# A change to a kernel

A Trainium2 kernel in raw Bass. Each change is traced through the code before it is run; then its result is given, and at the end why.

## The inputs

From the reference program:

~~~python
kernel_name = 'mk_adj_resnorm_d4_adj_64_d46c98'
~~~

The reference program's inputs, by name, type and shape:

~~~text
x: float32 [3327, 64]
adj: float32 [3327, 3327]
L0_gnn_W: float32 [64, 128]
L1_gnn_weight: float32 [64, 64]
L1_gnn_bias: float32 [64]
L2_gnn_W: float32 [128, 64]
L2_gnn_b: float32 [64]
L3_gnn_weight: float32 [64, 64]
L3_gnn_bias: float32 [64]
~~~

## The kernel

This version passes the check below. Parts that the changes do not touch are left out, as marked.

~~~python
import concourse.bass as bass
from concourse import mybir
from contextlib import ExitStack
import numpy as np
P = 128
N = 3327
NT = (N + P - 1) // P
NPAD = NT * P
C = 64
CA = C + 1
CW = 4
W = CW * P
CHUNKS = [(t, min(CW, NT - t)) for t in range(0, NT, CW)]
NC = len(CHUNKS)
NQ = NT // 2
SPLIT = 3
MAX_NEIGH = 100
LN_EPS = 1e-5
MIN_NORM = 1e-15
TANH_CLIP = 1.0 - 1e-05
LN_FLOOR = 1e-18
OFF_ID, OFF_TRI = 0, P
(OFF_W0X, OFF_W0N, OFF_W2X, OFF_W2N, OFF_B1, OFF_B2, OFF_B3, OFF_W1, OFF_W3,
 NPAR) = (2 * P + i * C for i in range(10))
KG = C + 2
DVE_Q = (3, 7, 11)
POOL_Q = tuple(q for q in range(NQ) if q not in DVE_Q)
RING = 8
MK = 5
MR = 2 * MK
WR = 4
def adj_resnorm_program(nc, adjT, xin, xTin, params, out):
    f32, bf16 = mybir.dt.float32, mybir.dt.bfloat16
    u8, i16 = mybir.dt.uint8, mybir.dt.int16
    ALU, ACT, AX = mybir.AluOpType, mybir.ActivationFunctionType, mybir.AxisListType.X
    PAIRS = [(A, J, min(nt, J - I0 + 1), min(nt, J - I0)) for A, (I0, nt) in enumerate(CHUNKS) for J in range(I0, NT)]
    NP_ = len(PAIRS)
    FIRST = [min(k for k, p in enumerate(PAIRS) if p[0] == A) for A in range(NC)]
    LAST = [max(k for k, p in enumerate(PAIRS) if p[0] == A) for A in range(NC)]
    MIRRORS = [sum(1 for p in PAIRS[:k + 1] if p[3]) for k in range(NP_)]
    FLUSH = [(A, max(t, I0 + 1), min(t + CW, NT)) for A, (I0, _) in enumerate(CHUNKS) for t in range(I0, NT, CW)]
    FLUSH_AT = [max(k for k, p in enumerate(PAIRS) if p[0] == A and p[1] < hi) for A, lo, hi in FLUSH]
    FLUSH_OF = {(p[0], p[1]): min(f for f in range(len(FLUSH)) if FLUSH_AT[f] >= k) for k, p in enumerate(PAIRS)}
    SIDE = [(FLUSH_AT[f] + 4, 0, f) for f in range(len(FLUSH))]
    for A in range(NC):
        turns = (4, 5, 6, 8, 9, 10, 11) if A < NC - 3 else (4, 4, 5, 5, 5, 6, 7)
        SIDE += [(LAST[A] + turn, 1 + i, A) for i, turn in enumerate(turns)]
        if A + 1 < NC:
            SIDE += [(FIRST[A] + 1 + i, 8 + i, A + 1) for i in range(3)]
    SIDE.sort()
    LOOP = NP_ + 3
    def side_work(s, steps):
        for turn, step, c in SIDE:
            if step in steps and (turn == s or (s == LOOP - 1 and turn > s)):
                steps[step](c)
    LOADS = [("c", c, q) for c in range(NC) for q in range(NQ)]
# ... lines 57 to 61 left out
    for n, (kind, k, _) in enumerate(LOADS):
        count[n % RING] += 32 if kind == "p" and PAIRS[k][3] else 16
        ARRIVE.append(count[n % RING])
    HUSE = [("m", 0), ("m", 1)]
    for s in range(LOOP):
        if 0 <= s - 2 < NP_ and PAIRS[s - 2][3]:
            HUSE.append(("h", s - 2))
        side_work(s, {9: lambda A: HUSE.extend([("m", 2 * A), ("m", 2 * A + 1)])})
    HB = {use: 6 + i % 2 for i, use in enumerate(HUSE)}
    ctx = ExitStack()
    with ctx:
        def sb(name, shape, dt=f32):
            return ctx.enter_context(nc.sbuf_tensor(name, shape, dt))
        def sem(name):
            return ctx.enter_context(nc.semaphore(name))
        def wait(eng, s, v):
            if v > 0:
                eng.wait_ge(s, v)
        par = sb("par", [P, NPAR])
        XA = sb("XA", [P, NT, CA])
        XB = sb("XB", [P, NT, CA])
        w8 = sb("w8", [P, NT, NPAD], u8)
        ring = sb("ring", [P, RING, 2 * W])
        gramM = sb("gramM", [KG, NPAD])
        gramX = sb("gramX", [P, 2, 2, W])
        mirror = sb("mirror", [P, NPAD])
        scratch = sb("scratch", [P, 15, W])
        pb = sb("pb", [P, 2 * CW * C + 2 * CW * KG + CW * CA])
        tri = sb("tri", [P, P], bf16)
        neg = sb("neg", [P, P], bf16)
        s3 = (mirror[:, 0:NT * SPLIT * C // 2].bitcast(bf16)
              .rearrange("p (t s c) -> p t s c", s=SPLIT, c=C))
        small = sb("small", [P, 16, NT])
        cst = sb("cst", [P, 4])
        one = cst[:, 3:4]
        PS = ctx.enter_context(nc.psum_tensor("PS", [P, 8, W], f32))
        ident = par[:, OFF_ID:OFF_ID + P]
        b_all = lambda off, nt: par[:, off:off + C].unsqueeze(1).to_broadcast([P, nt, C])
        deg, dcl, rdeg0, rdeg2, x2, Bv, coef, Bc, n2, nrm, mean, var, std, rstd, sdot, Av = (
            small[:, i, :] for i in range(16))
        d2b = [scratch[:, i, :] for i in (0, 1)]
        rb = [scratch[:, i, :] for i in (2, 3, 4)]
        tb = d2b
        lpb = [scratch[:, i, :] for i in (5, 6)]
        lmb = [scratch[:, i, :] for i in (7, 8)]
        hb = [scratch[:, i, :] for i in (9, 10)]
        kdb = [scratch[:, i, :] for i in (11, 12)]
        ktb = [scratch[:, i, :] for i in (13, 14)]
        maskb = [scratch[:, i, :].bitcast(bf16).rearrange("p (j w) -> p j w", j=2) for i in (0, 1, 2, 11, 12)]
        runb = [scratch[:, (3, 4, 5, 6, 13)[i // 2], (i % 2) * W // 2:(i % 2 + 1) * W // 2].bitcast(bf16) for i in range(MR)]
        sum_pool = [gramX[:, i, :, :].rearrange("p a w -> p (a w)") for i in (0, 1)]
        sum_dve = [scratch[:, i:i + 2, :].rearrange("p a w -> p (a w)") for i in (7, 9)]
        WB = NT * P // 2
        wide = [scratch[:, :, :].rearrange("p a w -> p (a w)")[:, i * WB:(i + 1) * WB].bitcast(i16)
# ... lines 116 to 118 left out
        accT = mirror[:, NPAD - W:NPAD]
        yb = pb[:, 0:CW * C].rearrange("p (t c) -> p t c", c=C)
        sq = pb[:, CW * C:2 * CW * C].rearrange("p (t c) -> p t c", c=C)
        rf = pb[:, 2 * CW * C:2 * CW * C + 2 * CW * KG].rearrange("p (t a c) -> p t a c", a=2, c=KG)
        pv = pb[:, 2 * CW * C + 2 * CW * KG:].rearrange("p (t c) -> p t c", c=CA)
        sqall = scratch[:, :, :].rearrange("p a w -> p (a w)")[:, 0:NT * C].rearrange("p (t c) -> p t c", c=C)
        s_par, s_x, s_xTin, s_out = sem("s_par"), sem("s_x"), sem("s_xTin"), sem("s_out")
        s_ld = [sem(f"s_ld{i}") for i in range(RING)]
        s_cst = sem("s_cst")
        s_dve, s_act = sem("s_dve"), sem("s_act")
        s_mask, s_run, s_odd, s_w8, s_cnt, s_sumd, s_sump, s_sum, s_xT2, s_xT2c = (
            sem("s_" + n) for n in ("mask", "run", "odd", "w8", "cnt", "sumd", "sump", "sum", "xT2", "xT2c"))
        S_ = {st: {n: sem(f"{n}{st}") for n in ("grp", "accT", "z", "var", "std", "feat", "new", "xT", "xTc",
                                                 "sup")} for st in (0, 2)}
        s_d2, s_D, s_relu, s_v, s_r, s_a, s_l, s_L, s_h, s_hT, s_kd, s_kt, s_agg = (
            sem("q_" + n) for n in ("d2", "D", "relu", "v", "r", "a", "l", "L", "h", "hT", "kd", "kt", "agg"))
        s_mT, s_mc, s_rf, s_t, s_lv, s_go1, s_fl = (sem("q_" + n) for n in ("mT", "mc", "rf", "t", "lv", "go1", "fl"))
# ... lines 136 to 139 left out
        def bc(ap, nt, c=C):
            return ap.unsqueeze(2).to_broadcast([P, nt, c])
        slot = lambda n: ring[:, n % RING, :]
        WACT = [I for I in range(NT) if I % 3 == 2]
        WDVE = [I for I in range(NT) if I % 3 != 2]
        G3 = CHUNKS
        def summed(g):
            c, q = divmod(g, NQ)
            if q in POOL_Q:
                return s_sump, c * (len(POOL_Q) - 1) + max(POOL_Q.index(q), 1)
            return s_sumd, c * len(DVE_Q) + DVE_Q.index(q) + 1
# ... lines 151 to 188 left out
        def arrived(eng, n):
            wait(eng, s_ld[n % RING], ARRIVE[n])
        def tiles():
            for c in range(NC):
                for u in range(NT):
                    yield c * NT + u, c, u, NT - 1 - u
        @block.gpsimd
        def _(pool):
# ... lines 197 to 201 left out
            for c in range(NC):
# ... lines 203 to 208 left out
                for q in POOL_Q[1:]:
                    arrived(pool, c * NQ + q)
                    nc.gpsimd.tensor_tensor(sums, load(0) if q == 1 else sums, load(q), ALU.add).then_inc(s_sump, 1)
                    wait(pool, *summed(c * NQ + q))
            for s in range(NP_ + 3):
                k = s - 1
                if 0 <= k < NP_:
                    w = PAIRS[k][2] * P
                    wait(pool, s_l, k + 1)
                    nc.gpsimd.tensor_tensor(lpb[k % 2][:, 0:w], lpb[k % 2][:, 0:w], lmb[k % 2][:, 0:w],
                                       ALU.subtract).then_inc(s_L, 1)
                k = s - 2
                if 0 <= k < NP_:
                    w = PAIRS[k][2] * P
                    wait(pool, s_h, k + 1)
                    arrived(pool, L1_BASE + k)
                    wait(pool, s_agg, k - 1)
# ... lines 226 to 228 left out
        def _(dve):
            chain = [0]
            def link(ins):
                chain[0] += 1
                ins.then_inc(s_dve, 1)
                dve.wait_ge(s_dve, chain[0])
            v = nc.vector
            def centre(y, lo, hi):
                link(v.reduce_sum(mean[:, lo:hi], y, AX))
                link(v.tensor_scalar(mean[:, lo:hi], mean[:, lo:hi], 1.0 / C, None, ALU.mult))
                return v.tensor_tensor(y, y, bc(mean[:, lo:hi], hi - lo), ALU.subtract)
            def norm_first(y, s, lo, hi, done):
                link(centre(y, lo, hi))
                link(v.tensor_tensor(s, y, y, ALU.mult))
                v.reduce_sum(var[:, lo:hi], s, AX).then_inc(done, 1)
            def norm_last(y, dst, lo, hi):
                link(v.reciprocal(rstd[:, lo:hi], std[:, lo:hi]))
                return v.tensor_tensor(dst, y, bc(rstd[:, lo:hi], hi - lo), ALU.mult)
            def column_sums(c):
                w = 2 * CHUNKS[c][1] * P
                wait(dve, s_sumd, (c + 1) * len(DVE_Q))
                wait(dve, s_sump, (c + 1) * (len(POOL_Q) - 1))
                v.tensor_tensor(sum_dve[c % 2][:, 0:w], sum_dve[c % 2][:, 0:w], sum_pool[c % 2][:, 0:w], ALU.add).then_inc(s_sum, 1)
            def post_b(st, c):
                I0, nt = CHUNKS[c]
                hi = I0 + nt
                q = S_[st]
                X = XA[:, I0:hi, 0:C]
                y, s = yb[:, 0:nt, :], sq[:, 0:nt, :]
                z = PS[:, 6, 0:nt * 2 * C].rearrange("p (t a c) -> p t a c", a=2, c=C)
                wait(dve, q["z"], c + 1)
                if st == 0:
                    link(v.tensor_copy(deg[:, I0:hi], PS[:, 5, 0:nt]))
                    link(v.tensor_scalar(rdeg0[:, I0:hi], deg[:, I0:hi], 1.0, None, ALU.add))
                    link(v.tensor_scalar(rdeg2[:, I0:hi], rdeg0[:, I0:hi], 1.0, None, ALU.max))
                    link(v.reciprocal(rdeg0[:, I0:hi], rdeg0[:, I0:hi]))
                    link(v.reciprocal(rdeg2[:, I0:hi], rdeg2[:, I0:hi]))
                    link(v.tensor_tensor(y, z[:, :, 0, :], bc(rdeg0[:, I0:hi], nt), ALU.mult))
                    link(v.tensor_tensor(y, z[:, :, 1, :], y, ALU.add))
                    link(v.tensor_tensor(y, y, X, ALU.add))
                else:
                    link(v.tensor_tensor(y, z[:, :, 0, :], bc(rdeg2[:, I0:hi], nt), ALU.mult))
                    link(v.tensor_tensor(y, z[:, :, 1, :], y, ALU.add))
                    link(v.tensor_tensor(y, y, b_all(OFF_B2, nt), ALU.add))
                    link(v.tensor_scalar(y, y, 0.0, None, ALU.max))
                    link(v.tensor_tensor(s, y, y, ALU.mult))
                    v.reduce_sum(n2[:, I0:hi], s, AX).then_inc(s_n2, 1)
                    wait(dve, s_nrm, 1 + c + 1)
                    link(v.tensor_scalar(nrm[:, I0:hi], nrm[:, I0:hi], 1e-12, None, ALU.max))
                    link(v.reciprocal(nrm[:, I0:hi], nrm[:, I0:hi]))
                    link(v.tensor_tensor(y, y, bc(nrm[:, I0:hi], nt), ALU.mult))
                    link(v.tensor_tensor(y, y, X, ALU.add))
                centre(y, I0, hi).then_inc(q["var"], 1)
            def post_c(st, c):
                I0, nt = CHUNKS[c]
                hi = I0 + nt
                q = S_[st]
                y, s = yb[:, 0:nt, :], sq[:, 0:nt, :]
                new = XB[:, I0:hi, 0:C]
                wait(dve, q["std"], c + 1)
                norm_last(y, new, I0, hi).then_inc(q["feat"], 1)
            def support(c):
                I0, nt = CHUNKS[c]
                wait(dve, S_[2]["sup"], c + 1)
                z = PS[:, 4, 0:nt * C].rearrange("p (t c) -> p t c", c=C)
                y, s = yb[:, 0:nt, :], sq[:, 0:nt, :]
                sc = float(2 ** (127 - MAX_NEIGH))
                link(v.tensor_scalar(y, z, sc, None, ALU.mult))
                link(v.tensor_copy(s3[:, I0:I0 + nt, 0, :], y))
                link(v.tensor_tensor(s, y, s3[:, I0:I0 + nt, 0, :], ALU.subtract))
                link(v.tensor_copy(s3[:, I0:I0 + nt, 1, :], s))
                v.tensor_tensor(s3[:, I0:I0 + nt, 2, :], s, s3[:, I0:I0 + nt, 1, :],
                                ALU.subtract).then_inc(s_x1, 1)
            v.memset(rf[:, :, 0, C + 1:KG], 1.0)
            v.memset(mirror[C:2 * C, 0:P], 0.0)
            wait(dve, s_par, 16)
            v.tensor_copy(tri[:, :], par[:, OFF_TRI:OFF_TRI + P]).then_inc(s_cst, 1)
            def hooks(st, c, q):
                if c < 0:
                    return
                if q == 3 and st == 0:
                    column_sums(c)
                if q == 6:
                    post_b(st, c)
                if q == 8:
                    post_c(st, c)
                if q == 10 and st == 2:
                    support(c)
            def mask(g):
                if g >= NC * NQ:
                    return
                c, q = divmod(g, NQ)
                w = CHUNKS[c][1] * P
                arrived(dve, g)
                wait(dve, s_cnt, 2 * (g - MK) + 2)
                v.tensor_scalar(maskb[g % MK][:, :, 0:w],
                                slot(g).rearrange("p (j w) -> p j w", j=2)[:, :, 0:w],
                                0.0, None, ALU.not_equal).then_inc(s_mask, 1)
            NG = NC * NQ
# ... lines 328 to 357 left out
            wait(dve, S_[0]["new"], NC)
            link(v.tensor_scalar(dcl[:, :], deg[:, :], 1e-8, None, ALU.max))
            link(v.reciprocal(dcl[:, :], dcl[:, :]))
            link(v.tensor_scalar(Bv[:, :], x2[:, :], -1.0, 1.0, ALU.mult, ALU.add))
            link(v.tensor_scalar(coef[:, :], Bv[:, :], MIN_NORM, 0.5, ALU.max, ALU.mult))
            link(v.tensor_tensor(coef[:, :], coef[:, :], dcl[:, :], ALU.mult))
            v.tensor_tensor(Bc[:, :], Bv[:, :], coef[:, :], ALU.mult).then_inc(s_go1, 1)
            def gram_rows(A):
                I0, nt = CHUNKS[A]
                x2c = x2[:, I0:I0 + nt].unsqueeze(2)
                wait(dve, S_[0]["xT"], NC)
                wait(dve, s_mT, 2 * A)
                for a in (0, 1):
                    v.tensor_copy(rf[:, 0:nt, a, 0:C], XB[:, I0:I0 + nt, 0:C])
                    v.tensor_copy(rf[:, 0:nt, a, C + a:C + a + 1], x2c)
                    last = v.memset(rf[:, 0:nt, a, C + 1 - a:C + 2 - a], 1.0)
                last.then_inc(s_rf, 1)
            def flush(f):
                A, lo, hi = FLUSH[f]
                if lo >= hi:
                    return
                wait(dve, s_agg, FLUSH_AT[f] + 1)
                wait(dve, s_fl, f)
                src = PS[C:2 * C, 2 + f % 2, (lo % CW) * P:(lo % CW + hi - lo) * P]
                dst = mirror[C:2 * C, lo * P:hi * P]
                if A == 0:
                    v.tensor_copy(dst, src).then_inc(s_fl, 1)
                else:
                    v.tensor_tensor(dst, src, dst, ALU.add).then_inc(s_fl, 1)
            def aggregate(A):
                lo, nt = CHUNKS[A]
                hi = lo + nt
                X = XB[:, lo:hi, 0:C]
                rows = PS[:, A % 2, 0:nt * P].rearrange("p (t a c) -> p t a c", a=2, c=C)
                V, U = pv[:, 0:nt, 0:C], pv[:, 0:nt, C:CA]
# ... lines 393 to 405 left out
            def tangent(A):
                lo, nt = CHUNKS[A]
                hi = lo + nt
                z = PS[:, A % 2, 0:nt * C].rearrange("p (t c) -> p t c", c=C)
                wait(dve, s_pz, A + 1)
                link(v.tensor_tensor(XA[:, lo:hi, 0:C], z, b_all(OFF_B1, nt), ALU.add))
                link(v.tensor_tensor(yb[:, 0:nt, :], XA[:, lo:hi, 0:C], XA[:, lo:hi, 0:C], ALU.mult))
                link(v.reduce_sum(n2[:, lo:hi], yb[:, 0:nt, :], AX))
                v.memset(sdot[:, lo:hi], 0.0).then_inc(s_pzr, 1)
            steps = {0: flush, 3: aggregate, 7: tangent, 8: gram_rows}
            gram_rows(0)
            for s in range(LOOP):
                k = s - 1
                if 0 <= k < NP_:
                    w = PAIRS[k][2] * P
                    wait(dve, s_r, k + 1)
                    v.tensor_tensor(tb[k % 2][:, 0:w], d2b[k % 2][:, 0:w], rb[k % 3][:, 0:w], ALU.mult).then_inc(s_t, 1)
                    wait(dve, s_t, k + 1)
                    v.tensor_scalar(tb[k % 2][:, 0:w], tb[k % 2][:, 0:w], TANH_CLIP, None, ALU.min).then_inc(s_a, 1)
                k = s
                if k < NP_:
                    w = PAIRS[k][2] * P
                    wait(dve, s_D, k + 1)
                    wait(dve, s_relu, k + 1)
                    v.scalar_tensor_tensor(rb[k % 3][:, 0:w], PS[:, 4, 0:w], MIN_NORM, d2b[k % 2][:, 0:w],
                                           ALU.max, ALU.mult).then_inc(s_v, 1)
                k = s - 2
                if 0 <= k < NP_:
                    w = PAIRS[k][2] * P
                    wait(dve, s_L, k + 1)
                    wait(dve, s_kd, k - 1)
                    wait(dve, s_hT, MIRRORS[k - 2] if k >= 2 else 0)
                    v.tensor_tensor(hb[k % 2][:, 0:w], lpb[k % 2][:, 0:w], rb[k % 3][:, 0:w], ALU.mult).then_inc(s_h, 1)
                k = s - 3
                if 0 <= k < NP_ and PAIRS[k][3]:
                    wm = PAIRS[k][3] * P
                    wait(dve, s_hT, MIRRORS[k])
# ... lines 443 to 447 left out
            Y = XA[:, :, 0:C]
# ... lines 449 to 460 left out
            def widen(I):
                wait(dve, s_l3, I - WR + 1)
                v.tensor_scalar(wide[I % WR], w8[:, :, I * P:(I + 1) * P], float(P), None,
                                ALU.mult).then_inc(s_wdv, 1)
# ... lines 465 to 489 left out
        def _(act):
            a = nc.scalar
            def copy_accT(st, c):
                nt = CHUNKS[c][1]
                wait(act, S_[st]["grp"], (c + 1) * NQ)
                wait(act, S_[st]["z"], c)
                a.copy(accT[:, 0:nt * P], PS[:, c % 2, 0:nt * P]).then_inc(S_[st]["accT"], 1)
            def deviation(lo, hi, ready, n, done):
                wait(act, ready, n)
                a.activation(std[:, lo:hi], var[:, lo:hi], ACT.Sqrt, bias=cst[:, 0:1], scale=1.0 / C).then_inc(done, 1)
            act_chain = [0]
            def link(ins):
                act_chain[0] += 1
                ins.then_inc(s_act, 1)
                act.wait_ge(s_act, act_chain[0])
            def squares(y, dst, lo, hi):
                for i in range(hi - lo):
                    last = a.activation(sq[:, i, :], y[:, i, :], ACT.Square, accum_out=dst[:, lo + i:lo + i + 1])
                link(last)
            def norm_std(st, c):
                I0, nt = CHUNKS[c]
                if st == 2:
                    wait(act, s_n2, c + 1)
                    a.activation(nrm[:, I0:I0 + nt], n2[:, I0:I0 + nt], ACT.Sqrt).then_inc(s_nrm, 1)
                wait(act, S_[st]["var"], c + 1)
                squares(yb, var, I0, I0 + nt)
                deviation(I0, I0 + nt, S_[st]["var"], c + 1, S_[st]["std"])
            def features(c):
                I0, nt = CHUNKS[c]
                hi = I0 + nt
                wait(act, S_[0]["feat"], c + 1)
                squares(XB[:, I0:hi, 0:C], x2, I0, hi)
                wait(act, S_[0]["xT"], c)
                a.activation(XB[:, I0:hi, C:CA], x2[:, I0:hi].unsqueeze(2), ACT.Identity, bias=1.0)
                a.copy(rf[:, 0:nt, 0, C:C + 1], x2[:, I0:hi].unsqueeze(2))
                a.mul(rf[:, 0:nt, 0, 0:C], XB[:, I0:hi, 0:C], -2.0).then_inc(S_[0]["new"], 1)
            def copy_xT(st, c):
                I0, nt = CHUNKS[c]
                wait(act, S_[st]["xT"], c + 1)
                rows = KG if st == 0 else C
                a.copy(gramM[0:rows, I0 * P:(I0 + nt) * P], PS[0:rows, 7, 0:nt * P]).then_inc(S_[st]["xTc"], 1)
            def hooks(st, c, u):
                if c < 0:
                    return
                if u == 3:
                    copy_accT(st, c)
                if u == 15:
                    norm_std(st, c)
                if u == 18 and st == 0:
                    features(c)
                if u == 22:
                    copy_xT(st, c)
# ... lines 542 to 549 left out
                hooks(0, NC - 1, u)
            def moving_copy(A):
                nt = CHUNKS[A][1]
                for a_ in (0, 1):
                    use = 2 * A + a_
                    wait(act, s_mT, use + 1)
                    wait(act, s_D, FIRST[A - 1] if A >= 2 else 0)
                    a.copy(gramX[0:KG, A % 2, a_, 0:nt * P], PS[0:KG, HB[("m", use)], 0:nt * P]).then_inc(s_mc, 1)
            def acc_copy(A):
                lo, nt = CHUNKS[A]
                wait(act, s_agg, LAST[A] + 1)
                a.copy(mirror[0:C, lo * P:(lo + nt) * P], PS[0:C, A % 2, 0:nt * P]).then_inc(s_pacc, 1)
            def agg_copy(A):
                lo, nt = CHUNKS[A]
                wait(act, s_pT, A + 1)
                a.copy(mirror[0:C, lo * P:(lo + nt) * P], PS[0:C, A % 2, 0:nt * P]).then_inc(s_pTc, 1)
# ... lines 566 to 568 left out
            for s in range(LOOP):
                k = s
                if k < NP_:
                    w = PAIRS[k][2] * P
                    wait(act, s_d2, k + 1)
                    wait(act, s_l, k - 1)
                    a.activation(d2b[k % 2][:, 0:w], PS[:, 5, 0:w], ACT.Relu).then_inc(s_relu, 1)
                k = s - 1
                if 0 <= k < NP_:
                    w = PAIRS[k][2] * P
                    wait(act, s_a, k + 1)
                    wait(act, s_h, k - 1)
                    a.activation(lpb[k % 2][:, 0:w], tb[k % 2][:, 0:w], ACT.Ln, bias=1.0)
                    a.activation(lmb[k % 2][:, 0:w], tb[k % 2][:, 0:w], ACT.Ln, bias=1.0, scale=-1.0).then_inc(s_l, 1)
                k = s
                if k < NP_:
                    w = PAIRS[k][2] * P
                    wait(act, s_v, k + 1)
                    a.activation(rb[k % 3][:, 0:w], rb[k % 3][:, 0:w], ACT.Ln, bias=cst[:, 1:2]).then_inc(s_lv, 1)
                    wait(act, s_lv, k + 1)
                    a.activation(rb[k % 3][:, 0:w], rb[k % 3][:, 0:w], ACT.Exp, scale=-0.5).then_inc(s_r, 1)
                side_work(s, steps)
            wait(act, s_pzr, NC)
            a.activation(nrm[:, :], n2[:, :], ACT.Sqrt).then_inc(s_nrm, 1)
            wait(act, s_v1, 1)
            a.activation(sdot[:, :], nrm[:, :], ACT.Tanh).then_inc(s_th, 1)
            deviation(0, NT, s_v1, 2, s_sd1)
            def widen(I):
                wait(act, s_l3, I - WR + 1)
                a.activation(wide[I % WR], w8[:, :, I * P:(I + 1) * P], ACT.Copy, scale=float(P)).then_inc(s_wac, 1)
# ... lines 599 to 617 left out
        def _(pe):
            T = nc.tensor
            def project(st, c):
                I0, nt = CHUNKS[c]
                WX, WN = (OFF_W0X, OFF_W0N) if st == 0 else (OFF_W2X, OFF_W2N)
# ... lines 623 to 642 left out
            def x_transposes(st, c):
                I0, nt = CHUNKS[c]
                wait(pe, S_[st]["new" if st == 0 else "feat"], c + 1)
                wait(pe, S_[st]["xTc"], c)
                for i in range(nt):
                    src = rf[:, i, 0, :] if st == 0 else XB[:, I0 + i, 0:C]
                    rows = KG if st == 0 else C
                    last = T.transpose(PS[0:rows, 7, i * P:(i + 1) * P], src, ident)
                last.then_inc(S_[st]["xT"], 1)
            def supports(c):
                I0, nt = CHUNKS[c]
                wait(pe, S_[2]["xTc"], c + 1)
                wait(pe, s_x1, 1 + c)
                for i in range(nt):
                    t = I0 + i
                    last = T.matmul(PS[:, 4, i * C:(i + 1) * C], gramM[0:C, t * P:(t + 1) * P],
                                    par[0:C, OFF_W3:OFF_W3 + C], start=True, stop=True)
                last.then_inc(S_[2]["sup"], 1)
            def hooks(st, c, q):
                if c < 0:
                    return
                if q == 4:
                    project(st, c)
                if q == 10:
                    x_transposes(st, c)
                if q == 11 and st == 2:
                    supports(c)
            def stream(st, base):
                sems = S_[st]
                for g in range(NC * NQ):
                    c, q = divmod(g, NQ)
                    w = CHUNKS[c][1] * P
                    J0 = NT - 2 - 2 * q
                    arrived(pe, base + g)
                    if q == 0:
                        wait(pe, sems["accT"], c - 1)
                    for half, jj in ((0, 1), (1, 0)):
                        last = T.matmul(PS[half * C:(half + 1) * C, c % 2, 0:w], XA[:, J0 + jj, 0:C],
                                        slot(base + g)[:, jj * W:jj * W + w], start=(q == 0), stop=(q == NQ - 1),
                                        skip_group_check=True)
                    last.then_inc(sems["grp"], 1)
                    for u in (2 * q, 2 * q + 1) if st == 0 else ():
                        t, jj = c * NT + u, 1 - u % 2
                        bank = PS[:, 2 + t % 3, 0:w]
                        wait(pe, s_mask, g + 1)
                        wait(pe, s_w8, t - 2)
                        last = T.matmul(bank, tri[:, :], maskb[g % MK][:, jj, 0:w], start=True, stop=(u == 0))
                        if u == 1:
                            last = T.matmul(bank, neg[:, :], maskb[g % MK][:, 1, 0:w], start=False, stop=True)
                        elif u > 1:
                            wait(pe, s_run, g if u % 2 == 0 else g + 1)
                            last = T.matmul(bank, neg[:, :], runb[t % MR][:, 0:w], start=False, stop=True)
                        last.then_inc(s_cnt, 1)
                    if st == 2 and g % 2 == 1 and g // 2 < NC:
                        own_transposes(g // 2)
                    hooks(st, c - 1, q)
                for q in range(NQ):
                    hooks(st, NC - 1, q)
            def own_transposes(c):
                I0, nt = CHUNKS[c]
                wait(pe, s_xT2c, c)
                for i in range(nt):
                    last = T.transpose(PS[0:C, 7, i * P:(i + 1) * P], XA[:, I0 + i, 0:C], ident)
                last.then_inc(s_xT2, 1)
# ... lines 707 to 710 left out
            def moving_transposes(A):
                nt = CHUNKS[A][1]
                wait(pe, s_rf, A + 1)
                for a_ in (0, 1):
                    release(("m", 2 * A + a_))
                    for i in range(nt):
                        last = T.transpose(PS[0:KG, HB[("m", 2 * A + a_)], i * P:(i + 1) * P], rf[:, i, a_, :], ident)
                    last.then_inc(s_mT, 1)
            def release(use):
                n = HUSE.index(use)
                if n >= 2:
                    kind, i = HUSE[n - 2]
                    if kind == "m":
                        wait(pe, s_mc, i + 1)
                    else:
                        wait(pe, s_kt, MIRRORS[i])
            def gram(k):
                A, J, nb, _ = PAIRS[k]
                w = nb * P
                G = gramM[:, J * P:(J + 1) * P]
                wait(pe, s_mc, 2 * A + 2)
                wait(pe, s_relu, k)
                T.matmul(PS[:, 5, 0:w], G, gramX[0:KG, A % 2, 1, 0:w], start=True, stop=True).then_inc(s_d2, 1)
                wait(pe, s_v, k)
                T.matmul(PS[:, 4, 0:w], G, gramX[0:KG, A % 2, 0, 0:w], start=True, stop=True).then_inc(s_D, 1)
            def sum_rows(A):
                lo, nt = CHUNKS[A]
                wait(pe, s_pacc, A + 1)
                wait(pe, s_fl, max(f for f in range(len(FLUSH)) if FLUSH[f][0] <= A and FLUSH[f][1] < lo + nt) + 1)
                for i in range(nt):
                    last = T.transpose(PS[:, A % 2, i * P:(i + 1) * P], mirror[:, (lo + i) * P:(lo + i + 1) * P], ident)
                last.then_inc(s_prow, 1)
            def agg_transposes(A):
                wait(pe, s_pagg, A + 1)
                for i in range(CHUNKS[A][1]):
                    last = T.transpose(PS[0:C, A % 2, i * P:(i + 1) * P], sq[:, i, :], ident)
                last.then_inc(s_pT, 1)
            def agg_project(A):
                lo, nt = CHUNKS[A]
                wait(pe, s_pTc, A + 1)
                for i in range(nt):
                    last = T.matmul(PS[:, A % 2, i * C:(i + 1) * C], mirror[0:C, (lo + i) * P:(lo + i + 1) * P],
                                    par[0:C, OFF_W1:OFF_W1 + C], start=True, stop=True)
                last.then_inc(s_pz, 1)
            steps = {2: sum_rows, 4: agg_transposes, 6: agg_project, 9: moving_transposes}
            wait(pe, S_[0]["xTc"], NC)
            wait(pe, s_w8, NC * NT)
            wait(pe, s_go1, 1)
            moving_transposes(0)
            gram(0)
            for s in range(LOOP):
                if s + 1 < NP_:
                    gram(s + 1)
                k = s - 2
                if 0 <= k < NP_:
                    wait(pe, s_h, k + 1)
                    if PAIRS[k][3]:
                        release(("h", k))
                        for i in range(PAIRS[k][3]):
                            last = T.transpose(PS[:, HB[("h", k)], i * P:(i + 1) * P], hb[k % 2][:, i * P:(i + 1) * P], ident)
                        last.then_inc(s_hT, 1)
                k = s - 3
                if 0 <= k < NP_:
                    A, J, nb, nm = PAIRS[k]
                    I0 = CHUNKS[A][0]
# ... lines 776 to 787 left out
                                            ktb[k % 2][:, i * P:(i + 1) * P], start=(J == FLUSH[f][1] and i == 0),
                                            stop=(i == nm - 1), skip_group_check=True)
                    last.then_inc(s_agg, 1)
                side_work(s, steps)
            wait(pe, s_x1, 1)
            stream(2, L2_BASE)
            wait(pe, s_x1, 1 + NC)
# ... lines 795 to 808 left out
_INPUTS = ("adjT", "xin", "xT", "params")
def kernel(x, adj, L0_gnn_W, L1_gnn_weight, L1_gnn_bias, L2_gnn_W, L2_gnn_b, L3_gnn_weight, L3_gnn_bias):
# ... lines 811 to 816 left out
    rows = lambda b: np.broadcast_to(np.asarray(b), (P, C))
# ... lines 818 to 823 left out
    xT = np.ascontiguousarray(np.pad(np.asarray(x), ((0, pad), (0, 0))).T)
    arrays = {"adjT": adjT, "xin": xin, "xT": xT, "params": params}
    nc = bacc.Bacc("TRN2", target_bir_lowering=False, num_devices=1)
    args = [nc.dram_tensor(n, arrays[n].shape, mybir.dt.float32, kind="ExternalInput").ap() for n in _INPUTS]
    out = nc.dram_tensor("out", (P, NT, C), mybir.dt.float32, kind="ExternalOutput").ap()
# ... lines 829 to 833 left out
~~~

## The check

Each version is built for the chip and then run in the instruction-level simulator with its race detector on. The run must end, and the outputs must be finite and agree with the reference within bounds. A version can fail by a data race, a semaphore race, a deadlock, NaN or inf, wrong values, a read of memory that it has not written, or a refusal by the build. The simulator fills memory that was never written with NaN and refuses most reads of bytes that still belong to an earlier tile.

## Change 1, to the kernel above

~~~diff
--- before.py
+++ after.py
@@ -23,6 +23,9 @@
 (OFF_W0X, OFF_W0N, OFF_W2X, OFF_W2N, OFF_B1, OFF_B2, OFF_B3, OFF_W1, OFF_W3,
  NPAR) = (2 * P + i * C for i in range(10))
 KG = C + 2
+BP = 96
+NBP = SPLIT * SPLIT
+KR = BP + NBP
 DVE_Q = (3, 7, 11)
 POOL_Q = tuple(q for q in range(NQ) if q not in DVE_Q)
 RING = 8
@@ -41,14 +44,14 @@
     FLUSH = [(A, max(t, I0 + 1), min(t + CW, NT)) for A, (I0, _) in enumerate(CHUNKS) for t in range(I0, NT, CW)]
     FLUSH_AT = [max(k for k, p in enumerate(PAIRS) if p[0] == A and p[1] < hi) for A, lo, hi in FLUSH]
     FLUSH_OF = {(p[0], p[1]): min(f for f in range(len(FLUSH)) if FLUSH_AT[f] >= k) for k, p in enumerate(PAIRS)}
-    SIDE = [(FLUSH_AT[f] + 4, 0, f) for f in range(len(FLUSH))]
+    SIDE = [(FLUSH_AT[f] + 6, 0, f) for f in range(len(FLUSH))]
     for A in range(NC):
-        turns = (4, 5, 6, 8, 9, 10, 11) if A < NC - 3 else (4, 4, 5, 5, 5, 6, 7)
+        turns = (6, 7, 8, 10, 11, 12, 13) if A < NC - 3 else (6, 6, 7, 7, 7, 8, 9)
         SIDE += [(LAST[A] + turn, 1 + i, A) for i, turn in enumerate(turns)]
         if A + 1 < NC:
             SIDE += [(FIRST[A] + 1 + i, 8 + i, A + 1) for i in range(3)]
     SIDE.sort()
-    LOOP = NP_ + 3
+    LOOP = NP_ + 5
     def side_work(s, steps):
         for turn, step, c in SIDE:
             if step in steps and (turn == s or (s == LOOP - 1 and turn > s)):
@@ -62,11 +65,11 @@
     for n, (kind, k, _) in enumerate(LOADS):
         count[n % RING] += 32 if kind == "p" and PAIRS[k][3] else 16
         ARRIVE.append(count[n % RING])
-    HUSE = [("m", 0), ("m", 1)]
+    HUSE = [("m", 0)]
     for s in range(LOOP):
-        if 0 <= s - 2 < NP_ and PAIRS[s - 2][3]:
-            HUSE.append(("h", s - 2))
-        side_work(s, {9: lambda A: HUSE.extend([("m", 2 * A), ("m", 2 * A + 1)])})
+        if 0 <= s - 3 < NP_ and PAIRS[s - 3][3]:
+            HUSE.append(("h", s - 3))
+        side_work(s, {9: lambda A: HUSE.append(("m", A))})
     HB = {use: 6 + i % 2 for i, use in enumerate(HUSE)}
     ctx = ExitStack()
     with ctx:
@@ -82,11 +85,12 @@
         XB = sb("XB", [P, NT, CA])
         w8 = sb("w8", [P, NT, NPAD], u8)
         ring = sb("ring", [P, RING, 2 * W])
-        gramM = sb("gramM", [KG, NPAD])
-        gramX = sb("gramX", [P, 2, 2, W])
+        gramM = sb("gramM", [P, NPAD])
+        gramX = sb("gramX", [P, 2, W])
         mirror = sb("mirror", [P, NPAD])
-        scratch = sb("scratch", [P, 15, W])
-        pb = sb("pb", [P, 2 * CW * C + 2 * CW * KG + CW * CA])
+        scratch = sb("scratch", [P, 17, W])
+        pb = sb("pb", [P, 2 * CW * C + 2 * CW * KR + CW * CA])
+        parts = sb("parts", [P, SPLIT, NT], bf16)
         tri = sb("tri", [P, P], bf16)
         neg = sb("neg", [P, P], bf16)
         s3 = (mirror[:, 0:NT * SPLIT * C // 2].bitcast(bf16)
@@ -99,8 +103,10 @@
         b_all = lambda off, nt: par[:, off:off + C].unsqueeze(1).to_broadcast([P, nt, C])
         deg, dcl, rdeg0, rdeg2, x2, Bv, coef, Bc, n2, nrm, mean, var, std, rstd, sdot, Av = (
             small[:, i, :] for i in range(16))
-        d2b = [scratch[:, i, :] for i in (0, 1)]
-        rb = [scratch[:, i, :] for i in (2, 3, 4)]
+        factor = lambda J: gramM[BP:KR, J * P:J * P + P // 2].bitcast(bf16)
+        factorX = lambda A, w: gramX[BP:KR, A % 2, 0:w // 2].bitcast(bf16)
+        d2b = [scratch[:, i, :] for i in (0, 1, 15)]
+        rb = [scratch[:, i, :] for i in (2, 3, 4, 16)]
         tb = d2b
         lpb = [scratch[:, i, :] for i in (5, 6)]
         lmb = [scratch[:, i, :] for i in (7, 8)]
@@ -109,7 +115,7 @@
         ktb = [scratch[:, i, :] for i in (13, 14)]
         maskb = [scratch[:, i, :].bitcast(bf16).rearrange("p (j w) -> p j w", j=2) for i in (0, 1, 2, 11, 12)]
         runb = [scratch[:, (3, 4, 5, 6, 13)[i // 2], (i % 2) * W // 2:(i % 2 + 1) * W // 2].bitcast(bf16) for i in range(MR)]
-        sum_pool = [gramX[:, i, :, :].rearrange("p a w -> p (a w)") for i in (0, 1)]
+        sum_pool = [b.rearrange("p a w -> p (a w)") for b in (gramX[:, :, :], scratch[:, 15:17, :])]
         sum_dve = [scratch[:, i:i + 2, :].rearrange("p a w -> p (a w)") for i in (7, 9)]
         WB = NT * P // 2
         wide = [scratch[:, :, :].rearrange("p a w -> p (a w)")[:, i * WB:(i + 1) * WB].bitcast(i16)
@@ -119,8 +125,8 @@
         accT = mirror[:, NPAD - W:NPAD]
         yb = pb[:, 0:CW * C].rearrange("p (t c) -> p t c", c=C)
         sq = pb[:, CW * C:2 * CW * C].rearrange("p (t c) -> p t c", c=C)
-        rf = pb[:, 2 * CW * C:2 * CW * C + 2 * CW * KG].rearrange("p (t a c) -> p t a c", a=2, c=KG)
-        pv = pb[:, 2 * CW * C + 2 * CW * KG:].rearrange("p (t c) -> p t c", c=CA)
+        rf = pb[:, 2 * CW * C:2 * CW * C + 2 * CW * KR].rearrange("p (t a c) -> p t a c", a=2, c=KR)
+        pv = pb[:, 2 * CW * C + 2 * CW * KR:].rearrange("p (t c) -> p t c", c=CA)
         sqall = scratch[:, :, :].rearrange("p a w -> p (a w)")[:, 0:NT * C].rearrange("p (t c) -> p t c", c=C)
         s_par, s_x, s_xTin, s_out = sem("s_par"), sem("s_x"), sem("s_xTin"), sem("s_out")
         s_ld = [sem(f"s_ld{i}") for i in range(RING)]
@@ -128,7 +134,7 @@
         s_dve, s_act = sem("s_dve"), sem("s_act")
         s_mask, s_run, s_odd, s_w8, s_cnt, s_sumd, s_sump, s_sum, s_xT2, s_xT2c = (
             sem("s_" + n) for n in ("mask", "run", "odd", "w8", "cnt", "sumd", "sump", "sum", "xT2", "xT2c"))
-        S_ = {st: {n: sem(f"{n}{st}") for n in ("grp", "accT", "z", "var", "std", "feat", "new", "xT", "xTc",
+        S_ = {st: {n: sem(f"{n}{st}") for n in ("grp", "accT", "z", "var", "std", "feat", "x2", "fac", "new", "xT", "xTc",
                                                  "sup")} for st in (0, 2)}
         s_d2, s_D, s_relu, s_v, s_r, s_a, s_l, s_L, s_h, s_hT, s_kd, s_kt, s_agg = (
             sem("q_" + n) for n in ("d2", "D", "relu", "v", "r", "a", "l", "L", "h", "hT", "kd", "kt", "agg"))
@@ -211,13 +217,13 @@
                     nc.gpsimd.tensor_tensor(sums, load(0) if q == 1 else sums, load(q), ALU.add).then_inc(s_sump, 1)
                     wait(pool, *summed(c * NQ + q))
             for s in range(NP_ + 3):
-                k = s - 1
+                k = s - 2
                 if 0 <= k < NP_:
                     w = PAIRS[k][2] * P
                     wait(pool, s_l, k + 1)
                     nc.gpsimd.tensor_tensor(lpb[k % 2][:, 0:w], lpb[k % 2][:, 0:w], lmb[k % 2][:, 0:w],
                                        ALU.subtract).then_inc(s_L, 1)
-                k = s - 2
+                k = s - 3
                 if 0 <= k < NP_:
                     w = PAIRS[k][2] * P
                     wait(pool, s_h, k + 1)
@@ -287,6 +293,21 @@
                 new = XB[:, I0:hi, 0:C]
                 wait(dve, q["std"], c + 1)
                 norm_last(y, new, I0, hi).then_inc(q["feat"], 1)
+            def factor_parts(c):
+                I0, nt = CHUNKS[c]
+                hi = I0 + nt
+                B, r = Bv[:, I0:hi], Av[:, I0:hi]
+                wait(dve, S_[0]["x2"], c + 1)
+                link(v.tensor_scalar(B, x2[:, I0:hi], -1.0, 1.0, ALU.mult, ALU.add))
+                link(v.tensor_copy(parts[:, 0, I0:hi], B))
+                link(v.tensor_tensor(r, B, parts[:, 0, I0:hi], ALU.subtract))
+                link(v.tensor_copy(parts[:, 1, I0:hi], r))
+                link(v.tensor_tensor(parts[:, 2, I0:hi], r, parts[:, 1, I0:hi], ALU.subtract))
+                wait(dve, S_[0]["xT"], c)
+                for i in range(SPLIT):
+                    o = BP + SPLIT * i
+                    last = v.tensor_copy(rf[:, 0:nt, 0, o:o + SPLIT], bc(parts[:, i, I0:hi], nt, SPLIT))
+                last.then_inc(S_[0]["fac"], 1)
             def support(c):
                 I0, nt = CHUNKS[c]
                 wait(dve, S_[2]["sup"], c + 1)
@@ -299,7 +320,9 @@
                 link(v.tensor_copy(s3[:, I0:I0 + nt, 1, :], s))
                 v.tensor_tensor(s3[:, I0:I0 + nt, 2, :], s, s3[:, I0:I0 + nt, 1, :],
                                 ALU.subtract).then_inc(s_x1, 1)
+            link(v.memset(rf[:, :, :, :], 0.0))
             v.memset(rf[:, :, 0, C + 1:KG], 1.0)
+            v.memset(rf[:, :, 1, C:C + 1], 1.0)
             v.memset(mirror[C:2 * C, 0:P], 0.0)
             wait(dve, s_par, 16)
             v.tensor_copy(tri[:, :], par[:, OFF_TRI:OFF_TRI + P]).then_inc(s_cst, 1)
@@ -312,6 +335,8 @@
                     post_b(st, c)
                 if q == 8:
                     post_c(st, c)
+                if q == 10 and st == 0:
+                    factor_parts(c)
                 if q == 10 and st == 2:
                     support(c)
             def mask(g):
@@ -358,19 +383,18 @@
             wait(dve, S_[0]["new"], NC)
             link(v.tensor_scalar(dcl[:, :], deg[:, :], 1e-8, None, ALU.max))
             link(v.reciprocal(dcl[:, :], dcl[:, :]))
-            link(v.tensor_scalar(Bv[:, :], x2[:, :], -1.0, 1.0, ALU.mult, ALU.add))
             link(v.tensor_scalar(coef[:, :], Bv[:, :], MIN_NORM, 0.5, ALU.max, ALU.mult))
             link(v.tensor_tensor(coef[:, :], coef[:, :], dcl[:, :], ALU.mult))
             v.tensor_tensor(Bc[:, :], Bv[:, :], coef[:, :], ALU.mult).then_inc(s_go1, 1)
             def gram_rows(A):
                 I0, nt = CHUNKS[A]
-                x2c = x2[:, I0:I0 + nt].unsqueeze(2)
-                wait(dve, S_[0]["xT"], NC)
-                wait(dve, s_mT, 2 * A)
-                for a in (0, 1):
-                    v.tensor_copy(rf[:, 0:nt, a, 0:C], XB[:, I0:I0 + nt, 0:C])
-                    v.tensor_copy(rf[:, 0:nt, a, C + a:C + a + 1], x2c)
-                    last = v.memset(rf[:, 0:nt, a, C + 1 - a:C + 2 - a], 1.0)
+                hi = I0 + nt
+                wait(dve, s_mT, A)
+                v.tensor_copy(rf[:, 0:nt, 1, 0:C], XB[:, I0:hi, 0:C])
+                v.tensor_copy(rf[:, 0:nt, 1, C + 1:KG], x2[:, I0:hi].unsqueeze(2))
+                rows = rf[:, 0:nt, 1, BP:KR].rearrange("p t (a b) -> p t a b", b=SPLIT)
+                for i in range(SPLIT):
+                    last = v.tensor_copy(rows[:, :, :, i], bc(parts[:, i, I0:hi], nt, SPLIT))
                 last.then_inc(s_rf, 1)
             def flush(f):
                 A, lo, hi = FLUSH[f]
@@ -419,24 +443,25 @@
                 if 0 <= k < NP_:
                     w = PAIRS[k][2] * P
                     wait(dve, s_r, k + 1)
-                    v.tensor_tensor(tb[k % 2][:, 0:w], d2b[k % 2][:, 0:w], rb[k % 3][:, 0:w], ALU.mult).then_inc(s_t, 1)
+                    v.tensor_tensor(tb[k % 3][:, 0:w], d2b[k % 3][:, 0:w], rb[k % 4][:, 0:w], ALU.mult).then_inc(s_t, 1)
                     wait(dve, s_t, k + 1)
-                    v.tensor_scalar(tb[k % 2][:, 0:w], tb[k % 2][:, 0:w], TANH_CLIP, None, ALU.min).then_inc(s_a, 1)
+                    v.tensor_scalar(tb[k % 3][:, 0:w], tb[k % 3][:, 0:w], TANH_CLIP, None, ALU.min).then_inc(s_a, 1)
                 k = s
                 if k < NP_:
                     w = PAIRS[k][2] * P
                     wait(dve, s_D, k + 1)
                     wait(dve, s_relu, k + 1)
-                    v.scalar_tensor_tensor(rb[k % 3][:, 0:w], PS[:, 4, 0:w], MIN_NORM, d2b[k % 2][:, 0:w],
+                    wait(dve, s_h, k - 3)
+                    v.scalar_tensor_tensor(rb[k % 4][:, 0:w], PS[:, 4 + k % 2, 0:w], MIN_NORM, d2b[k % 3][:, 0:w],
                                            ALU.max, ALU.mult).then_inc(s_v, 1)
-                k = s - 2
+                k = s - 3
                 if 0 <= k < NP_:
                     w = PAIRS[k][2] * P
                     wait(dve, s_L, k + 1)
                     wait(dve, s_kd, k - 1)
                     wait(dve, s_hT, MIRRORS[k - 2] if k >= 2 else 0)
-                    v.tensor_tensor(hb[k % 2][:, 0:w], lpb[k % 2][:, 0:w], rb[k % 3][:, 0:w], ALU.mult).then_inc(s_h, 1)
-                k = s - 3
+                    v.tensor_tensor(hb[k % 2][:, 0:w], lpb[k % 2][:, 0:w], rb[k % 4][:, 0:w], ALU.mult).then_inc(s_h, 1)
+                k = s - 4
                 if 0 <= k < NP_ and PAIRS[k][3]:
                     wm = PAIRS[k][3] * P
                     wait(dve, s_hT, MIRRORS[k])
@@ -502,10 +527,13 @@
                 act_chain[0] += 1
                 ins.then_inc(s_act, 1)
                 act.wait_ge(s_act, act_chain[0])
-            def squares(y, dst, lo, hi):
+            def squares(y, dst, lo, hi, done=None):
                 for i in range(hi - lo):
                     last = a.activation(sq[:, i, :], y[:, i, :], ACT.Square, accum_out=dst[:, lo + i:lo + i + 1])
-                link(last)
+                if done is None:
+                    link(last)
+                else:
+                    last.then_inc(done, 1)
             def norm_std(st, c):
                 I0, nt = CHUNKS[c]
                 if st == 2:
@@ -518,7 +546,8 @@
                 I0, nt = CHUNKS[c]
                 hi = I0 + nt
                 wait(act, S_[0]["feat"], c + 1)
-                squares(XB[:, I0:hi, 0:C], x2, I0, hi)
+                squares(XB[:, I0:hi, 0:C], x2, I0, hi, S_[0]["x2"])
+                wait(act, S_[0]["x2"], c + 1)
                 wait(act, S_[0]["xT"], c)
                 a.activation(XB[:, I0:hi, C:CA], x2[:, I0:hi].unsqueeze(2), ACT.Identity, bias=1.0)
                 a.copy(rf[:, 0:nt, 0, C:C + 1], x2[:, I0:hi].unsqueeze(2))
@@ -527,6 +556,9 @@
                 I0, nt = CHUNKS[c]
                 wait(act, S_[st]["xT"], c + 1)
                 rows = KG if st == 0 else C
+                if st == 0:
+                    for i in range(nt):
+                        a.copy(factor(I0 + i), PS[BP:KR, 7, i * P:(i + 1) * P])
                 a.copy(gramM[0:rows, I0 * P:(I0 + nt) * P], PS[0:rows, 7, 0:nt * P]).then_inc(S_[st]["xTc"], 1)
             def hooks(st, c, u):
                 if c < 0:
@@ -550,11 +582,11 @@
                 hooks(0, NC - 1, u)
             def moving_copy(A):
                 nt = CHUNKS[A][1]
-                for a_ in (0, 1):
-                    use = 2 * A + a_
-                    wait(act, s_mT, use + 1)
-                    wait(act, s_D, FIRST[A - 1] if A >= 2 else 0)
-                    a.copy(gramX[0:KG, A % 2, a_, 0:nt * P], PS[0:KG, HB[("m", use)], 0:nt * P]).then_inc(s_mc, 1)
+                wait(act, s_mT, A + 1)
+                wait(act, s_D, FIRST[A - 1] if A >= 2 else 0)
+                bank = HB[("m", A)]
+                a.copy(gramX[0:KG, A % 2, 0:nt * P], PS[0:KG, bank, 0:nt * P])
+                a.copy(factorX(A, nt * P), PS[BP:KR, bank, 0:nt * P]).then_inc(s_mc, 1)
             def acc_copy(A):
                 lo, nt = CHUNKS[A]
                 wait(act, s_agg, LAST[A] + 1)
@@ -571,22 +603,22 @@
                 if k < NP_:
                     w = PAIRS[k][2] * P
                     wait(act, s_d2, k + 1)
-                    wait(act, s_l, k - 1)
-                    a.activation(d2b[k % 2][:, 0:w], PS[:, 5, 0:w], ACT.Relu).then_inc(s_relu, 1)
-                k = s - 1
+                    wait(act, s_l, k - 2)
+                    a.activation(d2b[k % 3][:, 0:w], PS[:, 4 + k % 2, 0:w], ACT.Relu).then_inc(s_relu, 1)
+                k = s - 2
                 if 0 <= k < NP_:
                     w = PAIRS[k][2] * P
                     wait(act, s_a, k + 1)
                     wait(act, s_h, k - 1)
-                    a.activation(lpb[k % 2][:, 0:w], tb[k % 2][:, 0:w], ACT.Ln, bias=1.0)
-                    a.activation(lmb[k % 2][:, 0:w], tb[k % 2][:, 0:w], ACT.Ln, bias=1.0, scale=-1.0).then_inc(s_l, 1)
+                    a.activation(lpb[k % 2][:, 0:w], tb[k % 3][:, 0:w], ACT.Ln, bias=1.0)
+                    a.activation(lmb[k % 2][:, 0:w], tb[k % 3][:, 0:w], ACT.Ln, bias=1.0, scale=-1.0).then_inc(s_l, 1)
                 k = s
                 if k < NP_:
                     w = PAIRS[k][2] * P
                     wait(act, s_v, k + 1)
-                    a.activation(rb[k % 3][:, 0:w], rb[k % 3][:, 0:w], ACT.Ln, bias=cst[:, 1:2]).then_inc(s_lv, 1)
+                    a.activation(rb[k % 4][:, 0:w], rb[k % 4][:, 0:w], ACT.Ln, bias=cst[:, 1:2]).then_inc(s_lv, 1)
                     wait(act, s_lv, k + 1)
-                    a.activation(rb[k % 3][:, 0:w], rb[k % 3][:, 0:w], ACT.Exp, scale=-0.5).then_inc(s_r, 1)
+                    a.activation(rb[k % 4][:, 0:w], rb[k % 4][:, 0:w], ACT.Exp, scale=-0.5).then_inc(s_r, 1)
                 side_work(s, steps)
             wait(act, s_pzr, NC)
             a.activation(nrm[:, :], n2[:, :], ACT.Sqrt).then_inc(s_nrm, 1)
@@ -643,10 +675,12 @@
             def x_transposes(st, c):
                 I0, nt = CHUNKS[c]
                 wait(pe, S_[st]["new" if st == 0 else "feat"], c + 1)
+                if st == 0:
+                    wait(pe, S_[0]["fac"], c + 1)
                 wait(pe, S_[st]["xTc"], c)
                 for i in range(nt):
                     src = rf[:, i, 0, :] if st == 0 else XB[:, I0 + i, 0:C]
-                    rows = KG if st == 0 else C
+                    rows = KR if st == 0 else C
                     last = T.transpose(PS[0:rows, 7, i * P:(i + 1) * P], src, ident)
                 last.then_inc(S_[st]["xT"], 1)
             def supports(c):
@@ -711,11 +745,10 @@
             def moving_transposes(A):
                 nt = CHUNKS[A][1]
                 wait(pe, s_rf, A + 1)
-                for a_ in (0, 1):
-                    release(("m", 2 * A + a_))
-                    for i in range(nt):
-                        last = T.transpose(PS[0:KG, HB[("m", 2 * A + a_)], i * P:(i + 1) * P], rf[:, i, a_, :], ident)
-                    last.then_inc(s_mT, 1)
+                release(("m", A))
+                for i in range(nt):
+                    last = T.transpose(PS[0:KR, HB[("m", A)], i * P:(i + 1) * P], rf[:, i, 1, :], ident)
+                last.then_inc(s_mT, 1)
             def release(use):
                 n = HUSE.index(use)
                 if n >= 2:
@@ -724,15 +757,19 @@
                         wait(pe, s_mc, i + 1)
                     else:
                         wait(pe, s_kt, MIRRORS[i])
-            def gram(k):
+            def distances(k):
                 A, J, nb, _ = PAIRS[k]
                 w = nb * P
-                G = gramM[:, J * P:(J + 1) * P]
-                wait(pe, s_mc, 2 * A + 2)
-                wait(pe, s_relu, k)
-                T.matmul(PS[:, 5, 0:w], G, gramX[0:KG, A % 2, 1, 0:w], start=True, stop=True).then_inc(s_d2, 1)
-                wait(pe, s_v, k)
-                T.matmul(PS[:, 4, 0:w], G, gramX[0:KG, A % 2, 0, 0:w], start=True, stop=True).then_inc(s_D, 1)
+                wait(pe, s_mc, A + 1)
+                wait(pe, s_v, k - 1)
+                T.matmul(PS[:, 4 + k % 2, 0:w], gramM[0:KG, J * P:(J + 1) * P], gramX[0:KG, A % 2, 0:w],
+                         start=True, stop=False, skip_group_check=True).then_inc(s_d2, 1)
+            def denominators(k):
+                A, J, nb, _ = PAIRS[k]
+                w = nb * P
+                wait(pe, s_relu, k + 1)
+                T.matmul(PS[:, 4 + k % 2, 0:w], factor(J), factorX(A, w), start=False, stop=True,
+                         skip_group_check=True).then_inc(s_D, 1)
             def sum_rows(A):
                 lo, nt = CHUNKS[A]
                 wait(pe, s_pacc, A + 1)
@@ -757,19 +794,11 @@
             wait(pe, s_w8, NC * NT)
             wait(pe, s_go1, 1)
             moving_transposes(0)
-            gram(0)
+            distances(0)
             for s in range(LOOP):
                 if s + 1 < NP_:
-                    gram(s + 1)
-                k = s - 2
-                if 0 <= k < NP_:
-                    wait(pe, s_h, k + 1)
-                    if PAIRS[k][3]:
-                        release(("h", k))
-                        for i in range(PAIRS[k][3]):
-                            last = T.transpose(PS[:, HB[("h", k)], i * P:(i + 1) * P], hb[k % 2][:, i * P:(i + 1) * P], ident)
-                        last.then_inc(s_hT, 1)
-                k = s - 3
+                    distances(s + 1)
+                k = s - 5
                 if 0 <= k < NP_:
                     A, J, nb, nm = PAIRS[k]
                     I0 = CHUNKS[A][0]
@@ -788,6 +817,16 @@
                                             ktb[k % 2][:, i * P:(i + 1) * P], start=(J == FLUSH[f][1] and i == 0),
                                             stop=(i == nm - 1), skip_group_check=True)
                     last.then_inc(s_agg, 1)
+                k = s - 3
+                if 0 <= k < NP_:
+                    wait(pe, s_h, k + 1)
+                    if PAIRS[k][3]:
+                        release(("h", k))
+                        for i in range(PAIRS[k][3]):
+                            last = T.transpose(PS[:, HB[("h", k)], i * P:(i + 1) * P], hb[k % 2][:, i * P:(i + 1) * P], ident)
+                        last.then_inc(s_hT, 1)
+                if s < NP_:
+                    denominators(s)
                 side_work(s, steps)
             wait(pe, s_x1, 1)
             stream(2, L2_BASE)
~~~

### Trace

1. The diff in order.
- Constants BP=96, NBP=9, KR=105.
- SIDE turns move by 2, and LOOP becomes NP_+5.
- HUSE has one `m` use per chunk, and `h` moves to s-3.
- gramM grows to 128 partitions; gramX becomes [P,2,W]; scratch has 17 rows; pb is wider; `parts` is new.
- `factor` and `factorX` are bf16 views. d2b has 3 slots, rb has 4, and sum_pool is relocated.
- Semaphores x2 and fac are added.
- Pool lags become s-2 and s-3.
- `factor_parts`, rf memsets and a rewritten `gram_rows` appear on DVE.
- DVE pair stages: t at s-1, v at s, h at s-3, kt at s-4; PSUM bank is 4+k%2.
- ACT: `squares(done)`, factor copies, one moving copy, Ln pair at s-2.
- PE: KR-row transposes; `gram` is split into `distances(s+1)` first and `denominators(s)` last; aggregation at s-5, h transposes at s-3.

2. Space, in bytes per partition. NT=26 and NPAD=3328.
- par 3328, XA and XB 13520, w8 86528, ring 32768, gramM 13312, gramX 4096.
- mirror 13312, scratch 34816, pb 1612*4=6448, parts 156.
- tri and neg 512, small 1664, cst 16.
- The sum is 210476. The Trainium skill's SBUF page gives about 208 KiB usable, which is 212992. The printed buffers fit with about 2,300 to spare.

3. Is the algebra right? gramM rows hold [-2x, x2, 1] and the moving rows hold [x, 1, x2], so the first product is d2 = -2xy + x2 + y2. The nine extra rows are `o = BP + SPLIT * i` (p_i three times) against `rows[:, :, :, i]`, so they give every p_a*p_b, that is (1-x2)(1-y2). The sum is 1-2xy+x2*y2, the old D. Values agree, up to rounding.

4. Are the new bytes written before they are read? `link(v.memset(rf[:, :, :, :], 0.0))` fills columns 66..95, so the 105-row transposes read no stale bytes. Row 0's factor columns come from `factor_parts` before `fac`, which `x_transposes` waits for. `gram_rows` writes only slot 1, so losing the xT wait exposes nothing: its remaining `wait(dve, s_mT, A)` covers the prior transposes. Closed.

5. Do the operands suit the engine? `factor(J)` and `factorX` both start at partition 96 with 9 rows, a row-tile start that the tensor engine page lists. Both are bf16. Output is one bank: 512 fp32 columns.

6. Does the accumulation hold? `distances(k)` starts bank 4+k%2; `denominators(k)` adds with start=False after `wait(pe, s_relu, k + 1)`, so ACT's read is finished. A `distances(k+1)` in between touches the other bank, and the skill's PSUM page limits the clear to the written bank. Reuse waits for `s_v` at k-1, which is v(k-2). Closed.

7. Relocated sum_pool[1] lies on scratch rows 15 and 16. These become d2b[2] and rb[3], first written at k=2 and k=3, after `s_go1` orders ACT through PE; DVE itself performed the last `column_sums` read, which its own later `link` waits cover. No overlap in time.

8. HUSE order: m0, m1 (appended at s=2), h(1) at s=4, and so on. In the middle, m2 at s=28 follows h(25); pair 26 has no mirror, so h(27) follows. PE issues within a step in the same order as HUSE: h, then side work. `release` of h(27) needs kt(25), DVE step 29, while PE is at step 30. Nothing waits forward there.

9. Now the pair loop itself. PE step s reads:
- `distances(s + 1)`;
- aggregation of s-5;
- k=s-3: `wait(pe, s_h, k + 1)` (unconditional, outside the mirror test);
- `if s < NP_: denominators(s)`.

DVE step s reads:
- k=s-1: multiply and min;
- k=s: `wait(dve, s_D, k + 1)`, then v;
- k=s-3: `wait(dve, s_L, k + 1)` and `hb ... .then_inc(s_h, 1)`.

Question: can PE obtain h(s-3) before it issues D(s)?

10. First trips.
- Before the loop, PE issues distances(0).
- PE s=0: distances(1) waits s_v>=0, which is no wait. k=-3 is skipped. denominators(0) waits s_relu>=1 and raises s_D to 1.
- DVE s=0: s_D>=1 met, v(0), s_v=1.
- PE s=1: distances(2) needs s_v>=1; denominators(1), s_D=2. DVE s=1: t(0), v(1), s_v=2.
- PE s=2: distances(3) needs s_v>=2; denominators(2), s_D=3. DVE s=2: t(1), v(2), s_v=3.
- PE s=3: distances(4) needs s_v>=3, met. k=s-5=-2 is skipped. k=s-3=0: `wait(pe, s_h, 1)`. denominators(3) stands after this on the PE stream.
- DVE s=3: t(2) on `s_r>=3`, which ACT supplies at its step 2. Then k=3: `wait(dve, s_D, 4)`. s_D is 3, and only denominators(3) makes it 4. The first `s_h` increment, for k=0, comes after it in the same step.

11. Can another instruction break this? `s_h` is incremented only by the DVE hb multiply, and `s_D` only by `denominators`. ACT at step 3 can do Relu(3) because distances(3) is done, and Ln of pair 1 at k=s-2; it then blocks at `wait(act, s_v, 4)`. Pool can subtract pair 0, then needs s_h>=1. Neither feeds s_D or s_h. The omitted PE lines 776 to 787 lie inside the s-5 block, idle at s=3, and the omitted DVE lines 443 to 447 come after the hb block. So PE waits for h(0), which sits behind DVE's wait for D(3), which sits behind PE's wait: a closed cycle.

12. Does the old order hide the same thing? The old `gram(s+1)` issued D(s+1) at the head of step s, ahead of the `s_h` wait, so DVE always had D(s). Moving D(s) to the tail of step s, below the wait on h(s-3), created the cycle.

13. Remaining places. gramX reuse: `moving_copy(A)` waits s_D>=FIRST[A-1], covering all of chunk A-2's products. Flush and aggregation both shift by 2, so their relation stays.

14. Weighing: values, memory and operands hold on the printed lines. The cycle at s=3 depends on no timing and is reached before any aggregation. The forecast is that the run stops with PE on s_h>=1 and DVE on s_D>=4.

Verdict before the run: it deadlocks (chance of passing: 3 in 100).

### Result

The version deadlocked.

~~~text
DeadlockException: Deadlock detected!
simulate(): machine quiescent with 9 timeline(s) still parked — deadlock:
  Core 0: DVE waits for PE, PE waits for DVE.
  Core 0: DVE is stuck at I-2974 (EventSemaphore, just before kernel.py:455): q_D (Sem150) is 3 and must be >= 4. PE I-8507 (Matmult, kernel.py:771) would add 1, but comes 1 instruction after I-8506, where PE is stuck; 94 more instructions would add to it.
  Core 0: PE is stuck at I-8506 (EventSemaphore, just before kernel.py:771): q_h (Sem157) is 0 and must be >= 1. DVE I-2977 (TensorTensor, kernel.py:463) would add 1, but comes 2 instructions after I-2974, where DVE is stuck; 97 more instructions would add to it.
  Core 0: PL is stuck at I-1205 (EventSemaphore, just before kernel.py:232): q_h (Sem157) is 0 and must be >= 1. DVE I-2977 (TensorTensor, kernel.py:463) would add 1, but comes 2 instructions after I-2974, where DVE is stuck; 97 more instructions would add to it.
  Core 0: ACT is stuck at I-5839 (Activation, kernel.py:619): q_v (Sem152) is 3 and must be >= 4. DVE I-2975 (TensorScalarPtr, kernel.py:455) would add 1, but comes 1 instruction after I-2974, where DVE is stuck; 94 more instructions would add to it.
  Core 0: SP is stuck at I-435 (DMACopy, kernel.py:185): q_kd (Sem159) is 0 and must be >= 1. PL I-1206 (TensorTensor, kernel.py:232) would add 1, but comes 1 instruction af
~~~

## Trying a fix

Steps 9 to 11 found it. DVE's q_D 3, needing 4, is `wait(dve, s_D, 4)`; PE's q_h 0, needing 1, guards h(0) ahead of `denominators(3)`. The repair issues D(s) above the `s_h` wait; directly after `distances(s + 1)` also clears the aggregation's left-out waits.

~~~diff
--- before.py
+++ after.py
@@ -799,4 +799,6 @@
                 if s + 1 < NP_:
                     distances(s + 1)
+                if s < NP_:
+                    denominators(s)
                 k = s - 5
                 if 0 <= k < NP_:
@@ -826,6 +828,4 @@
                             last = T.transpose(PS[:, HB[("h", k)], i * P:(i + 1) * P], hb[k % 2][:, i * P:(i + 1) * P], ident)
                         last.then_inc(s_hT, 1)
-                if s < NP_:
-                    denominators(s)
                 side_work(s, steps)
             wait(pe, s_x1, 1)
~~~

D(s) now waits only for Relu(s), whose ACT predecessors need PE work of step s-1 or earlier. DVE then reaches v(s) and h(s-3), which free the transposes. The banks alternate, so `distances(s + 1)` leaves D(s)'s partial sum alone. No count or buffer changes. The risk is a second fault at a chunk border, a flush or the tail, where some waits lie in left-out lines; the lags traced there close. Chance of passing: 88 in 100.

The patched version passed the check.

The run confirms that issuing `denominators(s)` above the `s_h` wait clears the deadlock in the simulator; it did not run on a chip. The patch cures the fault and adds no wait, but the step's aggregation and transposes now stand behind the wait for Relu(s). That the aggregation's left-out waits needed the higher place is a guess. "D(s) now waits only for Relu(s)" is false: D(s) also stands behind the `s_v` and `s_mc` waits of `distances(s + 1)`.

## Why change 1 failed

The deciding rule comes from the code: an engine's stream stops at an unmet wait, so an increment placed below that wait cannot help to satisfy it. Before the change `gram(s + 1)` issued both products ahead of the step's `s_h` wait. The waits are hardware semaphores, so a chip would hang too; the Trainium skill's page on debugging hangs lists an unsatisfiable set of semaphore waits as a cause.

The trace in hindsight. The forecast was right, by the true cause. Steps 9 and 10 decided it.

Step 11 is false in one detail: "Pool can subtract pair 0, then needs s_h>=1". Pool's step 3 first subtracts pair 1 (`k = s - 2`, with ACT's Ln of pair 1 done) and only then waits for `s_h` >= 1, so it subtracts pairs 0 and 1. The cycle is unaffected. Step 1's "SIDE turns move by 2" is too wide: the turns counted from `FLUSH_AT` and `LAST` move, while those at `FIRST[A] + 1 + i` stay, as step 8 uses them.

The space sum recounts to 210476 bytes. Step 11 also touched left-out lines, but the printed block conditions keep them idle or after the hb block. The patched version settles in simulation the doubts on space, algebra and bf16 accumulation, whose code it keeps.

To carry over. When a change splits or moves a producer within a software-pipelined loop, follow each wait to the increment that satisfies it and on to the waits that stand above that increment, through every engine and step it reaches, and see that the chain never returns to its start. Begin with the first step at which each lagged wait becomes active (here s=3, before the blocks at s-4 and s-5 run).
